# A change to a kernel

A Trainium2 kernel in raw Bass. Each change is traced through the code before it is run; then its result is given, and at the end why.

## The inputs

The reference program's inputs, by name, type and shape:

~~~text
x: float32 [16, 64, 512]
ctx_1024: float32 [16, 1601, 512]
mask_1x1xSxS2_ik0: int32 [1, 1, 64, 1601]
L0_xattn_w_q: float32 [512, 512]
L0_xattn_w_k: float32 [512, 512]
L0_xattn_w_v: float32 [512, 512]
L0_xattn_w_o: float32 [512, 512]
L0_attn_w_qkv: float32 [512, 1536]
L0_attn_b_qkv: float32 [1536]
L0_attn_a_q: float32 [32, 16]
L0_attn_b_q: float32 [16, 32]
L0_attn_a_v: float32 [32, 16]
L0_attn_b_v: float32 [16, 32]
L0_attn_w_proj: float32 [512, 512]
L0_attn_b_proj: float32 [512]
L0_ffn_wg1: float32 [512, 128]
L0_ffn_bg1: float32 [128]
L0_ffn_wg2: float32 [128, 40]
L0_ffn_bg2: float32 [40]
L0_ffn_We: float32 [20, 512, 512]
L0_ffn_be: float32 [20, 512]
~~~

## The kernel

This version passes the check below. Parts that the changes do not touch are left out, as marked.

~~~python
import concourse.bass as bass
from concourse import mybir
from contextlib import ExitStack
class Tally:
    def __init__(self, sem):
        self.sem, self.n = sem, 0
    def on(self, ins):
        self.n += 1
        ins.then_inc(self.sem, 1)
        return ins
def perceiver(nc, t, out):
    f32, f32r, i32, u32 = mybir.dt.float32, mybir.dt.float32r, mybir.dt.int32, mybir.dt.uint32
    ALU, ACT, AX = mybir.AluOpType, mybir.ActivationFunctionType, mybir.AxisListType
    NB, D, T, CW, PW, NC_, E, X8 = 16, 512, 1024, 416, 96, 4, 20, 15
    EPS = 1e-5
    SCALE = 32.0 ** -0.5
    R, X, EARLY, SPLIT, RW = 8, 6, 4, 9, D + 4
    LAST = E + X8
    root = ExitStack()
    with root:
        def sem(name):
            return root.enter_context(nc.semaphore(name))
        def sb(name, shape, dt=f32, es=root):
            return es.enter_context(nc.sbuf_tensor(name, shape, dt))
# ... lines 25 to 30 stand in the diff
        mv = sb("mv", [128, 8, 2])
        rstd = sb("rstd", [128, 8])
        ident = cst[:, 0:128]
        iota20 = cst[:, 160:180]
        acc = sb("acc", [128, NB * 256 + 2 * NB * 8])
        acct = acc[:, 0:NB * 256].rearrange("p (b n) -> p b n", b=NB)
        nm, ls = [acc[:, NB * 256 + j * 128:NB * 256 + (j + 1) * 128].rearrange("p (b h) -> p b h", b=NB)
# ... lines 38 to 47 left out
        qc = sb("qc", [128, 4, T], f32, lasting)
# ... lines 49 to 77 left out
        xu = [sb(f"xu{j}", [128, 4, T], f32r) for j in range(2)]
        wh.append([sb(f"wh1{j}", [128, 4, D], f32r) for j in range(2)])
        bro = sb("bro", [128, D + 4 * 4 + 40])
        g1 = [sb(f"g1{j}", [128, 4, 128], f32r) for j in range(2)]
        gw = sb("gw", [128, 24])
        nbias = sb("nbias", [128, 8])
        bproj, bcol, bg2 = bro[:, 0:D], bro[:, D:D + 16], bro[:, D + 16:D + 36]
        mid = ExitStack()
# ... lines 86 to 92 stand in the diff
        mx2 = sb("mx2", [128, 2, 16], f32, mid)
        ls2 = sb("ls2", [128, 3, 16], f32, mid)
        mid.close()
        xm = sb("xm", [128, 2, D])
        hx = xm[:, :, :].rearrange("p j n -> p (j n)")
        be = sb("be", [E, D])
        hT = sb("hT", [128, T])
# ... lines 100 to 105 left out
        gT = sb("gT", [E, T])
# ... lines 107 to 124 left out
        p2 = [xall[:, 6:8, :].rearrange("p i n -> p (i n)").rearrange("p (t b k) -> p t b k", t=8, b=2), p2b[:, :, :, :]]
        bvr, g1raw = xall[:, 4, :], xall[:, 5, :].rearrange("p (k n) -> p k n", k=4)
        yo = [xm[:, 0, :], xm[:, 1, :], hT[:, 0:D], hT[:, D:T]]
        yga = wr[:, 0:4].rearrange("p r (a c) n -> p (r a) c n", c=2)
        xflat = [v[:, :, :].rearrange("p k n -> p (k n)") for v in xu]
# ... lines 130 to 133 left out
        upper, ones = cs2[:, 0:128], cs2[:, 128:256]
        tri, ks, e128, esh, jg = cs2[0:E, 256:296], cs2[0:E, 300:307], cs2[:, 320:340], cs2[:, 340:360], \
            cs2[0:1, 360:660]
        place_of = cs2[:, 660:676].bitcast(u32).rearrange("p (c i) -> p c i", c=2)
# ... lines 138 to 144 stand in the diff
            """.split()
        S = {n: sem(n) for n in names}
        d_we = [sem(f"d_we{i}") for i in range(R)]
        d_xi = [sem(f"d_xi{i}") for i in range(X)]
# ... lines 149 to 169 left out
        def columns(n):
            return slice(64 + CW * (n % 2), 64 + CW * (n % 2) + CW)
# ... lines 172 to 177 left out
        uses = [("q", m) for m in range(4)] + [("k", g) for g in range(4)] + [("q", 4 + m) for m in range(4)]
        for seg in range(NC_):
            for b in range(NB + 1):
                n = 16 * seg + b
                for g in range(4):
                    if b:
                        uses += [("t", 8 * (n - 1) + 2 * g), ("t", 8 * (n - 1) + 2 * g + 1)]
# ... lines 185 to 191 stand in the diff
        def read_by(what, i):
            if what == "t":
                return S["a_pt" if i % 2 else "v_pt"], i // 2 + 1
            if what == "k":
                return S["v_k" if i % 2 else "a_k"], i // 2 + 1
            return S[{"q": "a_q", "v": "a_v", "e": "v_x1"}[what]], i + 1
        def at(what, i):
            return pb[use_of[what, i] % 4]
        def freed(what, i):
            n = use_of[what, i]
            return [read_by(*use) for use in uses[n - 4:n - 3]] if n >= 4 else []
        def tensor(pe):
# ... lines 204 to 213 left out
            def queries(hf):
                pe.wait_ge(S["v_w"], 1)
                pe.wait_ge(S["v_xt"], 4 * hf + 4)
# ... lines 217 to 243 left out
            def s_part(n, half):
                b = n % 16
                pe.wait_ge(S["a_k"], 2 * n + half + 1)
                pe.wait_ge(S["v_k"], 2 * n + half + 1)
                pe.wait_ge(S["a_q"], 4 * (b // 8) + 4)
                if 2 * n + half:
                    pe.wait_ge(S["v_max"], 8 * n + 4 * half)
# ... lines 251 to 262 left out
            def t_part(n, p8):
                pe.wait_ge(S["g_pn"], 8 * n + p8 + 1)
                for ready in freed("t", 8 * n + p8):
                    pe.wait_ge(*ready)
                turn4(pe, at("t", 8 * n + p8), lambda i4: weight_columns(n, p8, i4)).then_inc(S["p_t"], 1)
            def pv_part(n, half):
                pe.wait_ge(S["v_pt"], 4 * n + 2 * half + 2)
                pe.wait_ge(S["a_pt"], 4 * n + 2 * half + 2)
                if half == 0:
                    pe.wait_ge(S["a_v"], made(n + 1))
                    if n:
                        pe.wait_ge(S["v_o"], n)
                for c in range(2):
                    for i4 in range(4):
                        for j in range(4):
                            g = 2 * half + c
                            last = pe.matmul(turned[32 * j:32 * j + 32, g, :],
                                             vv[:, (13 * (n // 4) + 3 * (n % 4) + i4) % 4, 128 * g + 32 * j:128 * g + 32 * j + 32],
                                             pt[:, j, i4, 64 * c:64 * c + 64], start=(i4 == 0), stop=(i4 == 3))
                last.then_inc(S["p_pv"], 1)
            def spread(n):
                pe.wait_ge(S["v_o"], n)
                for p8 in range(8):
                    half, j = divmod(p8, 4)
                    pe.wait_ge(S["v_dg"], 8 * (n - 16) + p8 + 1)
                    for c in range(2):
                        r = slice(64 * c, 64 * c + 64)
                        last = pe.matmul(scores[32 * j:32 * j + 32, 2 * half + c, 0:64], one32[r, :],
# ... lines 291 to 297 left out
            def early_out(i):
                pe.wait_ge(S["v_h"], i + 1)
                for ready in freed("e", i):
                    pe.wait_ge(*ready)
                out_product(i, oh, at("e", i)).then_inc(S["p_o"], 1)
            def redo():
                pe.drain().then_inc(S["s_redo"], 1)
                for i in range(EARLY):
                    pe.wait_ge(S["s_redo"], REDONE + 4 * i + 2)
                    out_product(i, oh, at("e", i)).then_inc(S["s_redo"], 1)
                pe.wait_ge(S["s_redo"], REDONE + 4 * EARLY)
# ... lines 309 to 322 stand in the diff
                        spread(n - 1)
                    if new:
                        for g in range(4):
# ... lines 326 to 360 left out
            def weight_lora(j, k):
# ... lines 362 to 364 left out
                last.then_inc(S["p_wl"], 1)
# ... lines 366 to 375 left out
            def out_tile(i):
                if i % 2:
                    pe.wait_ge(S["g_h"], i // 2 - 1)
                else:
                    pe.wait_ge(S["v_h"], EARLY + i // 2 - 1)
                pe.wait_ge(*before("o", i))
                project(i, wh[0], pb[bank_of("o", i)]).then_inc(S["p_o"], 1)
            def turn_norm(i):
                pe.wait_ge(S["a_nx"], i + 1)
                if i >= 2:
                    pe.wait_ge(S["v_n2"], i - 1)
                elif i == 1:
                    pe.wait_ge(S["v_wl"], 1)
                turn4(pe, pb[3 + i % 2], lambda k: xall[:, i, k * 128:(k + 1) * 128]).then_inc(S["p_n"], 1)
            def queries2(hf, m):
                pe.wait_ge(S["v_n2"], 4 * hf + 4)
                pe.wait_ge(S["v_wl"], 4)
                pe.wait_ge(*before("qd", 4 * hf + m))
                feature_major(m, hf, wh[1], pb[bank_of("qd", 4 * hf + m)]).then_inc(S["p_qd"], 1)
            def keys2(hf, m):
                pe.wait_ge(S["v_w2"], 1)
                pe.wait_ge(*before("kT", 4 * hf + m))
                feature_major(m, hf, wh[2], pb[bank_of("kT", 4 * hf + m)]).then_inc(S["p_kT"], 1)
            def values2(i):
                pe.wait_ge(S["v_wl"], 8)
                pe.wait_ge(*before("v2", i))
                project(i, wh[1], pb[bank_of("v2", i)]).then_inc(S["p_v2"], 1)
            pe.wait_ge(S["v_o"], NB)
# ... lines 404 to 409 left out
            turn_norm(0)
            turn_norm(1)
            pe.wait_ge(S["d_par"], 32)
            pe.wait_ge(S["v_wl"], 4)
            for c in range(4):
                pe.matmul(pb[6][:, c:c + 1], mbd[:, 0, :], bcol[:, c:c + 1], start=True, stop=True)
            for c in range(4):
                last = pe.matmul(pb[7][:, c * 128:(c + 1) * 128], bcol[:, 8 + c:9 + c].to_broadcast([128, 128]),
                                 mbd[:, 1, :], start=True, stop=True)
            last.then_inc(S["p_bl"], 1)
            out_tile(6)
            turn_norm(2)
            turn_norm(3)
# ... lines 423 to 429 stand in the diff
            for m in range(4):
                pe.wait_ge(*before("wl", 4 + m))
                weight_lora(1, m)
                keys2(0, m)
            for i in range(4):
                values2(i)
            def a_scores(i):
# ... lines 437 to 479 stand in the diff
                if what == "kT":
                    keys2(1, i - 4)
                elif what == "v2":
                    values2(i)
                elif what == "pj":
                    pe.wait_ge(S["v_w2"], 2)
                    pe.wait_ge(S["v_h2"], 2 * i + 2)
                    pe.wait_ge(*before("pj", i))
                    project(i, wh[0], pb[bank_of("pj", i)]).then_inc(S["p_pj"], 1)
                elif what == "n2":
                    pe.wait_ge(S["a_nx"], 8 + i + 1)
                    pe.wait_ge(*before("n2", i))
                    turn4(pe, pb[bank_of("n2", i)], lambda k: xrow[:, i, k * 128:(k + 1) * 128]).then_inc(S["p_n2"], 1)
                else:
                    pe.wait_ge(S["v_g1"], 1)
                    pe.wait_ge(S["v_n2"], 8 + 4 * i + 4)
                    pe.wait_ge(*before("g1", i))
                    for k in range(4):
                        last = mm3(pe, pb[bank_of("g1", i)][:, :], [w[:, k, :] for w in g1],
# ... lines 499 to 540 left out
            def turn_tokens(n):
                if n >= LAST:
                    return
                pe.wait_ge(d_xi[n % X], 16 * (n // X + 1))
                if n >= 2:
                    pe.wait_ge(S["v_xo"], n - 1)
                turn4(pe, pb[5 + n % 2], lambda k: xi[:, n % X, k * 128:(k + 1) * 128]).then_inc(S["p_xo"], 1)
# ... lines 548 to 565 left out
            for j in range(X8):
                guards.append(pe.If(more > j))
# ... lines 568 to 571 left out
        beside = [([("kT", 4)], [("kT", 5)], []), ([("kT", 6)], [("kT", 7)], []),
                  ([("v2", 4)], [("v2", 5)], []), ([("v2", 6)], [("pj", 0)], []),
                  ([("v2", 7)], [("pj", 1)], [("n2", 0)]), ([("pj", 2)], [], [("n2", 1)]),
                  ([("pj", 3)], [], [("n2", 2)]), ([("pj", 4)], [], [("n2", 3)]),
                  ([("pj", 5)], [("g1", 0)], [("n2", 4)]), ([("pj", 6)], [], [("n2", 5)]),
                  ([("pj", 7)], [], [("n2", 6)]), ([], [], [("n2", 7)]), ([], [], [("g1", 1)])]
        STEPS = len(beside)
        ring = [("o", i) for i in range(EARLY, 8)] + [("qd", m) for m in range(8)]
        ring += [use for m in range(4) for use in (("wl", 4 + m), ("kT", m))] + [("v2", i) for i in range(4)]
# ... lines 581 to 593 stand in the diff
                if b == bank[what, i]:
                    return read(*use)
            return S["s_bar"], BARRIER
        def last_of(b):
            return read(*[use for use, at in place if at == b][-1])
# ... lines 599 to 604 left out
        def scalar(act):
            def copy(dst, src):
                return act.activation(dst, src, ACT.Copy)
            def weight_hi(dst, src, arrived):
                act.wait_ge(*arrived)
                copy(dst[0][:, :, :], src).then_inc(S["a_w"], 1)
            def turn_x(i):
# ... lines 612 to 614 left out
                copy(xt[0][:, :, (i % 4) * 128:(i % 4 + 1) * 128], kview(pb[5 + i % 2])).then_inc(S["a_xt"], 1)
            def context(n):
# ... lines 617 to 621 left out
                copy(chi[:, :, columns(n)], craw[:, :, :]).then_inc(S["a_ctx"], 1)
            def k_part(n, g):
# ... lines 624 to 626 left out
                copy(kk[:, g, :], at("k", 4 * n + g)[:, 0:CW]).then_inc(S["a_k"], 1)
            def queries(hf):
                for m in range(4):
                    act.wait_ge(S["p_q"], 4 * hf + m + 1)
                    copy(qc[:, m, hf * 512:(hf + 1) * 512], at("q", 4 * hf + m)[:, :]).then_inc(S["a_q"], 1)
# ... lines 632 to 634 left out
            def redo():
                act.drain().then_inc(S["s_redo"], 1)
                for i in range(EARLY):
                    act.wait_ge(S["s_redo"], REDONE + 4 * i)
                    early_hi(i).then_inc(S["s_redo"], 1)
            def cross(seg):
                for n in range(16 * seg, 16 * seg + NB + 1):
# ... lines 642 to 662 left out
                    def value(j):
# ... lines 664 to 670 left out
                        copy(vv[:, j % 4, :], at("v", j)[:, :]).then_inc(S["a_v"], 1)
                    for g in range(4):
                        if g % 2 == 0:
                            value(made(n) + g // 2)
                        for p8 in (2 * g, 2 * g + 1):
                            b = n - 16 * seg
                            bias = nmn[:, s, p8:p8 + 1] if seg else nm[:, b, p8:p8 + 1]
# ... lines 678 to 687 left out
                    if not seg and 0 <= n - SPLIT < EARLY:
                        act.wait_ge(S["v_o"], 2 * (n - SPLIT) + 2)
                        early_hi(n - SPLIT).then_inc(S["a_h"], 1)
# ... lines 691 to 708 left out
            for seg in range(1, NC_):
                guards.append(act.If(count > seg))
# ... lines 711 to 716 left out
            act.drain().then_inc(S["s_bar"], 1)
            act.wait_ge(S["s_bar"], BARRIER)
            def weight_lora(j, k):
                act.wait_ge(S["p_wl"], 4 * j + k + 1)
# ... lines 721 to 735 stand in the diff
                               bias=bcol[:, 4 + m:5 + m]).then_inc(S["a_kT"], 1)
            def first_hi(i):
                dst = xu[0][:, :, i * 128:(i + 1) * 128].rearrange("p c (b q) -> p c b q", b=2)
                copy(dst, acct[:, 2 * i:2 * i + 2, :].rearrange("p b (c q) -> p c b q", c=4)).then_inc(S["a_h"], 1)
            def norm(n, i, dst):
                act.wait_ge(S["g_r"], n + 1)
                if n == 11:
                    act.wait_ge(S["v_v2"], 8)
# ... lines 744 to 747 left out
                act.activation(dst, x_sb[:, i, :], ACT.Identity, bias=nbias[:, i:i + 1],
                               scale=rstd[:, i:i + 1]).then_inc(S["a_nx"], 1)
            def norm_hi(i):
                act.wait_ge(S["p_n"], i + 1)
                copy(xu[0][:, :, i * 128:(i + 1) * 128], kview(pb[3 + i % 2])).then_inc(S["a_n"], 1)
            for i in range(EARLY, 8):
# ... lines 754 to 763 left out
            norm_hi(0)
            norm_hi(1)
            norm(5, 5, xall[:, 5, :])
# ... lines 767 to 785 stand in the diff
            act.wait_ge(d_raw[0], 80)
            copy(wh[0][0][:, :, :], raw[:, 0]).then_inc(S["a_w2"], 1)
            def we_hi(n):
# ... lines 789 to 795 left out
                else:
                    act.wait_ge(S["p_y"], n - 2)
                copy(wsplit[n % 3][0], wraws[n % R]).then_inc(S["a_we"] if n < E else S["a_wx"], 1)
# ... lines 799 to 805 stand in the diff
                if step < 2:
                    keys2(1, 2 * step)
                if 0 <= step - 4 < 8:
                    norm(8 + step - 4, step - 4, xrow[:, step - 4, 0:D])
                if step < 8:
                    i = step
                    pv = p2[i % 2].rearrange("p t b k -> p (t b k)")
                    act.wait_ge(S["v_sm"], 2 * i + 2)
                    act.activation(pv, pv, ACT.Exp, scale=SCALE).then_inc(S["a_e2"], 1)
                if 0 <= step - 1 < 8:
                    i = step - 1
                    for h in range(2):
                        act.wait_ge(S["p_t2"], 2 * i + h + 1)
                        if i >= 2:
                            act.wait_ge(S["p_a2"], 2 * (i - 2) + 2)
# ... lines 821 to 827 stand in the diff
                    i = step - 2
# ... lines 829 to 836 stand in the diff
                    copy(xu[0][:, :, i * 128:(i + 1) * 128], kview(pb[bank_of("n2", i)])).then_inc(S["a_n2"], 1)
                if step == 3:
                    act.wait_ge(S["d_g1"], 32)
                    copy(g1[0][:, :, :], g1raw).then_inc(S["a_g1"], 1)
# ... lines 841 to 850 left out
            for h in range(2):
                act.wait_ge(S[f"d_s0{h}"], 64)
                copy(xrow[:, 4 * h:4 * h + 4, D:D + 1], mg[:, 4 * h:4 * h + 4, 1:2])
                act.activation(xrow[:, 4 * h:4 * h + 4, D + 1:D + 2].bitcast(u32),
                               place_of[:, 1, 4 * h:4 * h + 4].unsqueeze(2), ACT.Copy).then_inc(S["a_mk"], 1)
            def turn_tokens(n):
# ... lines 857 to 863 left out
                copy(xo[0][:, n % 2], kview(pb[5 + n % 2])).then_inc(S["a_xo"], 1)
            def block_of(n):
# ... lines 866 to 877 left out
                act.wait_ge(d_xi[n % X], 16 * (n // X + 1))
                act.activation(yo[n % 4], pb[3 + n % 2][:, :], ACT.Identity,
                               scale=xi[:, n % X, D:D + 1]).then_inc(S["a_y"], 1)
# ... lines 881 to 891 left out
        def vector(dve):
            own = Tally(S["v_own"])
            def rest(dst, src, hi):
                return dve.tensor_tensor(dst, src, hi.bitcast(f32), ALU.subtract)
            def weight_lo(dst, src, n):
                dve.wait_ge(S["a_w"], n)
                rest(dst[1][:, :, :], src, dst[0][:, :, :]).then_inc(S["v_w"], 1)
# ... lines 899 to 902 left out
            def variance(i, n):
                dve.wait_ge(own.sem, own.n)
                dve.tensor_scalar(rstd[:, i:i + n], mv[:, i:i + n, 1], EPS, None, ALU.add).then_inc(S["v_var"], 1)
# ... lines 906 to 908 left out
            dve.tensor_reduce(cm[:, :], mska, AX.X, ALU.max, apply_absolute_value=True).then_inc(S["v_cap"], 1)
# ... lines 910 to 921 left out
            dve.tensor_reduce(fr[:, :], pb[7][0:4, 0:128], AX.X, ALU.max).then_inc(S["v_ids"], 1)
# ... lines 923 to 944 left out
            def turn_x(i):
                dve.wait_ge(S["a_xt"], i + 1)
                pv, c = kview(pb[5 + i % 2]), slice((i % 4) * 128, (i % 4 + 1) * 128)
                rest(xt[1][:, :, c], pv, xt[0][:, :, c]).then_inc(S["v_xt"], 1)
            def context(n):
# ... lines 950 to 953 left out
                rest(clo[:, :, c], craw[:, :, :], chi[:, :, c]).then_inc(S["v_ctx"], 1)
            def make_cap(seg):
# ... lines 956 to 958 left out
                dve.scalar_tensor_tensor(out=cap[:, :], in0=cap[:, :], scalar=-1e9, in1=excl[:, :], op0=ALU.add,
                                         op1=ALU.add).then_inc(S["v_cap"], 1)
# ... lines 961 to 985 left out
            def o_more(n, b):
# ... lines 987 to 998 left out
                dve.tensor_tensor(by_four(acct[:, b, :]), by_four(acct[:, b, :]), turned, ALU.add).then_inc(S["v_o"], 1)
# ... lines 1000 to 1002 left out
            def early_add(i):
                return dve.tensor_tensor(x_sb[:, i, :], x_sb[:, i, :], at("e", i)[:, :], ALU.add)
            def redo():
                dve.drain().then_inc(S["s_redo"], 1)
                for i in range(EARLY):
                    dve.wait_ge(S["s_redo"], REDONE + 4 * i + 1)
                    early_lo(i).then_inc(S["s_redo"], 1)
                    dve.wait_ge(S["s_redo"], REDONE + 4 * i + 3)
                    early_add(i).then_inc(S["s_redo"], 1)
            def cross(seg):
# ... lines 1013 to 1015 left out
                for n in range(16 * seg, 16 * seg + NB + 1):
                    b, s = n - 16 * seg, n % 2
                    old, new = b > 0, b < NB
                    for g in range(4):
                        if old:
                            p8 = 2 * g
                            dve.wait_ge(S["p_t"], 8 * (n - 1) + p8 + 1)
                            if 2 * (n - 1) + p8 // 4:
                                dve.wait_ge(S["p_pv"], 2 * (n - 1) + p8 // 4)
                            dve.tensor_copy(pt[:, p8 % 4, :, :].rearrange("p a c -> p (a c)"),
# ... lines 1026 to 1041 stand in the diff
                        weight_lo(wh[0], raw[:, 0], 4)
                    for p8 in range(8):
                        if p8 == 4 and b + 1 < NB:
                            context(n + 1)
                            if not seg and 0 <= n - 1 - SPLIT < EARLY:
                                dve.wait_ge(S["a_h"], n - SPLIT)
                                early_lo(n - 1 - SPLIT).then_inc(S["v_h"], 1)
# ... lines 1049 to 1054 left out
                        dve.tensor_tensor_reduce(
                            out=frame(p8), in0=scores[:, p8 % 4, :], in1=cap[:, :], scale=-1.0,
                            scalar=nm[:, b, p8:p8 + 1] if seg else 3e38, op0=ALU.add, op1=ALU.min,
                            accum_out=nmn[:, s, p8:p8 + 1] if seg else nm[:, b, p8:p8 + 1]).then_inc(S["v_max"], 1)
                        if p8 % 2 and seg:
                            c = slice(p8 - 1, p8 + 1)
                            dve.wait_ge(S["v_max"], 8 * n + p8 + 1)
                            dve.tensor_tensor(cor[:, s, c], nmn[:, s, c], nm[:, b, c],
                                              ALU.subtract).then_inc(S["v_cor"], 1)
# ... lines 1064 to 1092 left out
            for j in range(2):
                dve.tensor_tensor(mbd[:, j, :], mbd[:, j, :], ident, ALU.add).then_inc(S["v_lora"], 1)
# ... lines 1095 to 1117 left out
            def stat(i):
                own.on(dve.bn_stats(stats[:, i, :], x_sb[:, i, :]))
                dve.wait_ge(own.sem, own.n)
                own.on(dve.bn_aggr(mv[:, i, :], stats[:, i, :]))
                dve.wait_ge(own.sem, own.n)
                own.on(dve.tensor_scalar(rstd[:, i:i + 1], mv[:, i:i + 1, 1], EPS, None, ALU.add))
                dve.tensor_scalar(nbias[:, i:i + 1], mv[:, i:i + 1, 0], -1.0, None, ALU.mult).then_inc(S["v_r"], 1)
            def first_lo(i):
                dve.wait_ge(S["a_h"], i + 1)
                hi, lo = [v[:, :, i * 128:(i + 1) * 128].rearrange("p c (b q) -> p c b q", b=2) for v in xu]
                rest(lo, acct[:, 2 * i:2 * i + 2, :].rearrange("p b (c q) -> p c b q", c=4), hi).then_inc(S["v_h"], 1)
# ... lines 1129 to 1142 stand in the diff
                rest(xu[1][:, :, c], kview(pb[3 + i % 2]), xu[0][:, :, c]).then_inc(S["v_n2"], 1)
            def weight2(j, n):
                dve.wait_ge(S["a_w2"], n)
                rest(wh[j][1][:, :, :], raw[:, 0], wh[j][0][:, :, :]).then_inc(S["v_w2"], 1)
            def values2(i):
                dve.wait_ge(S["a_bv"], 1)
                dve.wait_ge(S["p_v2"], i + 1)
                dve.tensor_tensor(v2[:, i, :], pb[bank_of("v2", i)][:, :], bvr, ALU.add).then_inc(S["v_v2"], 1)
            def out_add(i):
                dve.wait_ge(S["p_o"], i + 1)
                dve.tensor_tensor(x_sb[:, i, :], x_sb[:, i, :], pb[bank_of("o", i)][:, :], ALU.add).then_inc(S["v_x1"], 1)
                dve.wait_ge(S["v_x1"], i + 1)
# ... lines 1155 to 1167 left out
            norm_lo(0)
            norm_lo(1)
            dve.wait_ge(S["p_bl"], 1)
            dve.tensor_copy(bl[:, :], pb[6][:, 0:4]).then_inc(S["v_bl"], 1)
            out_add(6)
# ... lines 1173 to 1184 stand in the diff
                values2(i)
# ... lines 1186 to 1205 stand in the diff
                for part in beside[step]:
                    for what, i in part:
                        if what == "v2":
                            values2(i)
                if step < 8:
# ... lines 1211 to 1214 left out
                    own.on(dve.tensor_reduce(ls2[:, i % 3, :], p2[i % 2].rearrange("p t b k -> p (t b) k"), AX.X,
                                             ALU.add))
                    dve.wait_ge(own.sem, own.n)
                    dve.reciprocal(ls2[:, i % 3, :], ls2[:, i % 3, :]).then_inc(S["v_rl2"], 1)
                if 0 <= step - 3 < 8:
# ... lines 1220 to 1222 left out
                    dve.tensor_tensor(x_sb[:, i, :], x_sb[:, i, :], pb[bank_of("pj", i)][:, :],
                                      ALU.add).then_inc(S["v_x2"], 1)
                    dve.wait_ge(S["v_x2"], i + 1)
                    stat(i)
                if 0 <= step - 2 < 8:
                    i = step - 2
# ... lines 1229 to 1236 stand in the diff
                    dve.wait_ge(S["a_n2"], i + 1)
                    rest(xu[1][:, :, c], kview(pb[bank_of("n2", i)]), xu[0][:, :, c]).then_inc(S["v_n2"], 1)
                if step == 3:
                    dve.wait_ge(S["a_g1"], 1)
                    rest(g1[1][:, :, :], g1raw, g1[0][:, :, :]).then_inc(S["v_g1"], 1)
            def we_lo(n):
                dve.wait_ge(S["a_we"] if n < E else S["a_wx"], n + 1 if n < E else n - E + 1)
                dve.tensor_tensor(wsplit[n % 3][1], wraws[n % R], wsplit[n % 3][0].bitcast(f32),
                                  ALU.subtract).then_inc(S["v_we"] if n < E else S["v_wx"], 1)
            we_lo(1)
            def chain(ins):
                own.on(ins)
# ... lines 1249 to 1252 left out
            chain(dve.tensor_tensor(pr[:, :, :], lg, bg2.unsqueeze(1).to_broadcast(wide), ALU.add))
            chain(dve.tensor_reduce(sg[:, :], pr[:, :, :], AX.X, ALU.max))
            dve.tensor_tensor(pr[:, :, :], pr[:, :, :], sg[:, :].unsqueeze(2).to_broadcast(wide),
                              ALU.subtract).then_inc(S["v_lg"], 1)
# ... lines 1257 to 1274 left out
            dve.tensor_tensor(sel[:, :, :], m12[:, 0, :, :], m12[:, 1, :, :], ALU.add).then_inc(S["v_sel"], 1)
            dve.wait_ge(S["v_sel"], 1)
            dve.tensor_reduce(pre[:, 8, :], sel[:, :, :].rearrange("p i e -> p e i"), AX.X,
                              ALU.add).then_inc(S["v_pre"], 1)
            dve.memset(pre[:, 0, :], 0.0)
            own.on(dve.tensor_copy(pre[:, 1, :], sel[:, 0, :]))
            for i in range(1, 7):
                dve.wait_ge(own.sem, own.n)
                ins = dve.tensor_tensor(pre[:, i + 1, :], pre[:, i, :], sel[:, i, :], ALU.add)
# ... lines 1284 to 1315 left out
            for hf in range(2):
                dve.wait_ge(S["p_gT"], hf + 1)
                dve.tensor_copy(gT[:, hf * 512:(hf + 1) * 512], pb[5 + hf][0:E, :]).then_inc(S["v_gT"], 1)
            for i in range(8):
                dve.wait_ge(S["p_be"], i + 1)
                dve.tensor_tensor(x_sb[:, i, :], x_sb[:, i, :], pb[i % 3][:, :], ALU.add).then_inc(S["v_y"], 1)
            def turn_tokens(n):
# ... lines 1323 to 1325 left out
                rest(xo[1][:, n % 2], kview(pb[5 + n % 2]), xo[0][:, n % 2]).then_inc(S["v_xo"], 1)
# ... lines 1327 to 1347 left out
            for n, i in enumerate(BY_DVE):
                dve.wait_ge(d_ga[i], 16)
                for c in range(2):
                    if c:
                        dve.wait_ge(S["v_out"], 2 * n + 1)
                    dve.tensor_tensor(x_sb[:, i, :], x_sb[:, i, :], yga[:, i, c, :], ALU.add).then_inc(S["v_out"], 1)
        BY_DVE, BY_POOL = (0, 2, 3, 5, 7), (1, 4, 6)
        def gpsimd(pool):
# ... lines 1356 to 1366 left out
            def redo():
                pool.drain().then_inc(S["s_redo"], 1)
# ... lines 1369 to 1393 left out
            def first_lo(i):
                pool.wait_ge(S["a_h"], i + 1)
                hi, lo = [v[:, :, i * 128:(i + 1) * 128].rearrange("p c (b q) -> p c b q", b=2) for v in xu]
                pool.tensor_tensor(lo, acct[:, 2 * i:2 * i + 2, :].rearrange("p b (c q) -> p c b q", c=4),
                                   hi.bitcast(f32), ALU.subtract).then_inc(S["g_h"], 1)
            own = Tally(S["g_ln"])
            def factors(n, i):
                pool.wait_ge(S["v_r"], n + 1)
                alone(pool.tensor_tensor(rstd[:, i:i + 1], rstd[:, i:i + 1], cst[:, 140:141], ALU.pow))
                pool.tensor_tensor(nbias[:, i:i + 1], nbias[:, i:i + 1], rstd[:, i:i + 1],
                                   ALU.mult).then_inc(S["g_r"], 1)
            first_lo(5)
            factors(0, 0)
            factors(1, 1)
# ... lines 1408 to 1415 stand in the diff
                pool.tensor_tensor(x_sb[:, i, :], x_sb[:, i, :], bproj, ALU.add).then_inc(S["g_xb"], 1)
                pool.wait_ge(S["g_xb"], i + 1)
            for i in range(STEPS - 2):
                if i >= 8:
                    factors(8 + i - 3, i - 3)
                    continue
                pool.wait_ge(S["v_rl2"], i + 1)
                for h in range(2):
                    pv = p2[i % 2][:, 4 * h:4 * h + 4].rearrange("p t b k -> p (t b) k")
                    pool.tensor_tensor(pv, pv, ls2[:, i % 3, 8 * h:8 * h + 8].unsqueeze(2).to_broadcast([128, 8, 64]),
# ... lines 1426 to 1428 left out
                if i >= 6:
                    pool.wait_ge(S["a_we"], 1)
                    pool.wait_ge(d_we[0], 16)
                    for k in (2 * (i - 6), 2 * (i - 6) + 1):
                        ins = pool.tensor_tensor(wsplit[0][1][:, k, :], wraws[0][:, k, :],
                                                 wsplit[0][0][:, k, :].bitcast(f32), ALU.subtract)
# ... lines 1435 to 1438 left out
            pool.tensor_tensor(wsplit[2][1], wraws[2], wsplit[2][0].bitcast(f32), ALU.subtract).then_inc(S["g_we"], 1)
# ... lines 1440 to 1451 left out
            def block_of(n):
                pool.wait_ge(d_xi[n % X], 16 * (n // X + 1))
# ... lines 1454 to 1466 left out
            for n, i in enumerate(BY_POOL):
                pool.wait_ge(d_ga[i], 16)
                for c in range(2):
                    if c:
                        pool.wait_ge(S["g_out"], 2 * n + 1)
                    pool.tensor_tensor(x_sb[:, i, :], x_sb[:, i, :], yga[:, i, c, :], ALU.add).then_inc(S["g_out"], 1)
        cleared = [(7 * j, 7) for j in range(5)]
        Z_ALL = 16 * (4 * len(cleared) + 1)
        def sync(sp):
# ... lines 1476 to 1501 left out
            def cross(seg, chunk):
                if seg == 1:
                    sp.wait_ge(S["p_o"], EARLY)
# ... lines 1505 to 1507 left out
                for b in range(NB - 1):
                    context(16 * seg + b + 1, b + 1, chunk)
                    if seg == 0 and b == 2:
                        sp.wait_ge(S["g_zero"], 1)
                        for first_, n_ in cleared:
                            for k in range(4):
                                sp.dma_start(t["xg"][first_ * 128:(first_ + n_) * 128,
                                                     k * 128:(k + 1) * 128].rearrange("(a p) n -> p a n", p=128),
                                             zero[:, :].unsqueeze(1).to_broadcast([128, n_, 128])).then_inc(
# ... lines 1517 to 1539 left out
            while guards:
                if len(guards) == 1:
                    sp.drain().then_inc(S["s_redo"], 1)
                    sp.wait_ge(S["s_redo"], BARRIER)
                    sp.dma_start(x_sb[:, 0:EARLY, :], xv[0:EARLY].rearrange("i p d -> p i d")).then_inc(S["s_redo"], 16)
# ... lines 1545 to 1549 left out
            sp.wait_ge(S["p_wl"], 4)
# ... lines 1551 to 1571 left out
            sp.wait_ge(S["p_n"], 8)
# ... lines 1573 to 1582 left out
            def load_tokens(n):
# ... lines 1584 to 1587 left out
                if n >= X:
                    sp.wait_ge(S["p_xo"], n - X + 1)
                    sp.wait_ge(d_yo[(n - X) % 4], 16 * ((n - X) // 4 + 1))
# ... lines 1591 to 1623 left out
            for i in range(8):
                sp.dma_start(yga[:, i], t["ys"][0:2 * T, :].rearrange("(c i p) n -> i p c n", c=2, i=8)[i]).then_inc(
# ... lines 1626 to 1639 left out
def kernel(**inputs):
# ... lines 1641 to 1645 left out
    NC, CW, K = 4, 416, 1601
# ... lines 1647 to 1720 left out
~~~

## The check

Each version is built for the chip and then run in the instruction-level simulator with its race detector on. The run must end, and the outputs must be finite and agree with the reference within bounds. A version can fail by a data race, a semaphore race, a deadlock, NaN or inf, wrong values, a read of memory that it has not written, or a refusal by the build. The simulator fills memory that was never written with NaN and refuses most reads of bytes that still belong to an earlier tile. The race detector takes semaphore waits and drains, with what follows from them, as order. Queue order serves between TensorE's matmuls and transposes, except in the row-tile case below; on another engine it does not order a compute instruction's write after an earlier compute instruction's read, whatever the distance. It also counts as data races, when nothing orders them, two engines on one PSUM bank and 32-partition quadrant, reads included; two matmuls from different row tiles of one tiling mode into one bank and quadrant; and two Pool instructions in which different Q7 cores both read or both write the same 16 partitions, the cores being counted from each operand's start partition. A wait on an engine's compute instruction covers its earlier compute instructions. Most reads of SBUF or PSUM bytes last written under another tensor's name are refused, padding included.

## Change 1, to the kernel above

~~~diff
--- before.py
+++ after.py
@@ -25,6 +25,7 @@
         banks = root.enter_context(nc.psum_tensor("bank", [128, 8, 512], f32))
         pb = [banks[:, i, :] for i in range(8)]
         scores, turned = banks[:, 4:8, 0:CW], banks[:, 4:8, CW:CW + 64]
+        scores2, turned2 = banks[:, 4:8, 0:256].rearrange("p j (t k) -> p j t k", t=4), banks[:, 4:6, 256:512]
         cst = sb("cst", [128, 384])
         x_sb = sb("x_sb", [128, 8, D])
         stats = sb("stats", [128, 8, 6])
@@ -86,7 +87,7 @@
         kT = sb("kT", [128, 4, T], f32, mid)
         wh.append([sb(f"wh2{j}", [128, 4, D], f32r, mid) for j in range(2)])
         v2 = sb("v2", [128, 8, D], f32, mid)
-        qd = sb("qd", [128, NB, 4, 128], f32, mid)
+        q2 = sb("q2", [128, 4, T], f32, mid)
         p2b = sb("p2b", [128, 8, 2, 64], f32, mid)
         pt2 = raw[:, 1].rearrange("p k n -> p (k n)").rearrange("p (s t q) -> p s t q", s=2, t=8)
         bl = sb("bl", [128, 4], f32, mid)
@@ -138,7 +139,7 @@
         names = """d_cst d_x0 d_x1 d_ctx d_cap d_z d_raw0 d_raw1 d_par
             v_own p_ids v_ids g_rstd v_mv v_var v_xn p_xt a_xt v_xt a_w v_w p_q a_q g_own g_zero
             a_ctx v_ctx p_k a_k v_k p_v a_v p_s v_max a_exp p_t a_pt v_pt p_pv v_o v_cap v_cor a_cor v_rl g_pn v_dg p_dg  v_lora s_bar
-            a_h v_h g_h p_o v_x1 s_redo v_r g_r g_ln a_nx p_n a_n v_n2 p_wl a_wl v_wl p_bl v_bl a_bv g_qd p_qd a_qd v_qd
+            a_h v_h g_h p_o v_x1 s_redo v_r g_r g_ln a_nx p_n a_n v_n2 p_wl a_wl v_wl p_bl v_bl a_bv p_qd a_qd v_qd
             p_kT a_kT p_v2 v_v2 a_w2 v_w2 g_we g_xb p_sc v_sm a_e2 v_rl2 g_p2 p_t2 a_t2 p_a2 a_h2 v_h2 p_pj v_x2 p_n2 a_n2
             d_g1 d_gate a_g1 v_g1 p_g1 a_gelu p_lg v_lg a_le v_sel v_pre p_cnt v_orep v_slot v_ji
             v_gt p_gT v_gT p_be v_y d_s00 d_s01 d_s1 a_mk g_out a_we v_we a_wx v_wx p_xo a_xo v_xo p_y a_y v_out d_out
@@ -185,7 +186,7 @@
                     if b < NB and n:
                         uses.append(("k", 4 * n + g))
                     if n == NB and not seg:
-                        uses.append(("e", g))
+                        uses += [[("e", 0)], [("e", 1)], [], [("e", 2), ("e", 3)]][g]
                 if b < NB:
                     uses += [("v", j) for j in range(made(n), made(n + 1))]
         use_of = {use: n for n, use in enumerate(uses)}
@@ -309,14 +310,24 @@
             def cross(seg):
                 for n in range(16 * seg, 16 * seg + NB + 1):
                     old, new = n > 16 * seg, n < 16 * seg + NB
+                    if n == NB and not seg:
+                        for p8 in range(4):
+                            t_part(n - 1, p8)
+                            if p8 % 2:
+                                early_out(p8 // 2)
+                        pv_part(n - 1, 0)
+                        for p8 in range(4, 8):
+                            t_part(n - 1, p8)
+                        early_out(2)
+                        pv_part(n - 1, 1)
+                        early_out(3)
+                        continue
                     for g in range(4):
                         if old:
                             t_part(n - 1, 2 * g)
                             t_part(n - 1, 2 * g + 1)
                         if new and n:
                             k_part(n, g)
-                        if n == NB and not seg:
-                            early_out(g)
                         if old and g % 2:
                             pv_part(n - 1, g // 2)
                     if old and seg:
@@ -423,7 +434,9 @@
             out_tile(7)
             for m in range(4):
                 queries2(0, m)
-                turn_norm(EARLY + m)
+                if m < 2:
+                    turn_norm(4 + 2 * m)
+                    turn_norm(5 + 2 * m)
             for m in range(4):
                 queries2(1, m)
             pe.wait_ge(d_raw[1], 48)
@@ -437,43 +450,42 @@
                 if i:
                     pe.wait_ge(S["v_sm"], 2 * i)
                 if i % 4 == 0:
-                    pe.wait_ge(S["a_qd"], 16)
-                    pe.wait_ge(S["v_qd"], 16)
+                    pe.wait_ge(S["a_qd"], 4)
+                    pe.wait_ge(S["v_qd"], 4)
                     pe.wait_ge(S["a_kT"], i + 4)
-                for b2 in range(2):
-                    for g in range(4):
-                        for u in range(2):
-                            r = slice(64 * u, 64 * u + 64)
-                            last = pe.matmul(pb[3 + u][:, (b2 * 4 + g) * 64:(b2 * 4 + g + 1) * 64],
-                                             qd[r, 2 * i + b2, g, :], kT[r, g, (2 * i + b2) * 64:(2 * i + b2 + 1) * 64],
-                                             start=True, stop=True)
-                            if b2 == 1 and g == 3:
-                                last.then_inc(S["p_sc"], 1)
+                if i >= 3:
+                    pe.wait_ge(S["v_h2"], 2 * (i - 3) + 2)
+                for half in range(2):
+                    for b2 in range(2):
+                        for c in range(2):
+                            for j in range(4):
+                                r, n, g = slice(32 * j, 32 * j + 32), 64 * (2 * i + b2), 2 * half + c
+                                last = pe.matmul(scores2[64 * c:64 * c + 64, j, 2 * half + b2, :], q2[r, g, n:n + 64],
+                                                 kT[r, g, n:n + 64], start=True, stop=True)
+                last.then_inc(S["p_sc"], 1)
             def a_turn(i):
                 for h in range(2):
                     pe.wait_ge(S["g_p2"], 2 * i + h + 1)
                     if i:
                         pe.wait_ge(S["a_t2"], 2 * i - 1 + h)
                     for j in range(4):
-                        last = pe.transpose(pb[5 + h][:, j * 128:(j + 1) * 128],
+                        last = pe.transpose(pb[2 + h][:, j * 128:(j + 1) * 128],
                                             p2[i % 2][:, 4 * h + j].rearrange("p b k -> p (b k)"), ident)
                     last.then_inc(S["p_t2"], 1)
             def a_values(i):
                 pe.wait_ge(S["a_t2"], 2 * i + 2)
                 pe.wait_ge(S["v_v2"], i + 1)
-                if i >= 2:
-                    pe.wait_ge(S["v_h2"], 2 * (i - 2) + 2)
-                else:
-                    pe.wait_ge(*last_of(2))
-                c = 256 * (i % 2)
+                pe.wait_ge(S["v_sm"], 2 * min(i + 2, 7) + 2)
+                if i:
+                    pe.wait_ge(S["v_h2"], 2 * (i - 1) + 2)
                 for g in range(4):
                     for j in range(4):
-                        u, e = divmod(j, 2)
+                        half, c = divmod(g, 2)
                         for b2 in range(2):
                             r = slice(64 * b2, 64 * b2 + 64)
-                            last = pe.matmul(pb[(7, 2)[b2]][32 * j:32 * j + 32, c + 64 * g:c + 64 * g + 64],
+                            last = pe.matmul(turned2[32 * j:32 * j + 32, b2, 64 * g:64 * g + 64],
                                              v2[r, i, 128 * g + 32 * j:128 * g + 32 * j + 32],
-                                             pt2[r, i % 2, 2 * g + u, 64 * e:64 * e + 64], start=True, stop=True)
+                                             pt2[r, i % 2, 4 * half + j, 64 * c:64 * c + 64], start=True, stop=True)
                             if g == 3 and j == 3:
                                 last.then_inc(S["p_a2"], 1)
             def dense(what, i):
@@ -581,13 +593,15 @@
         place = [(("wl", k), 4 + k) for k in range(4)] + [(use, n % 3) for n, use in enumerate(ring)]
         place += [(use, n % 2) for n, use in enumerate([use for step in beside for part in step for use in part])]
         bank = dict(place)
-        done = {"wl": ("v_wl", 0), "o": ("v_x1", 0), "qd": ("v_qd", 0), "kT": ("a_kT", 0), "v2": ("v_v2", 0),
+        done = {"wl": ("v_wl", 0), "o": ("v_x1", 0), "kT": ("a_kT", 0), "v2": ("v_v2", 0),
                 "pj": ("v_x2", 0), "n2": ("v_n2", 8), "g1": ("a_gelu", 0)}
         def bank_of(what, i):
             return bank[what, i]
         def read(what, i):
+            if what == "qd":
+                return S["v_qd" if i % 2 else "a_qd"], i // 2 + 1
             name, base = done[what]
-            return S[name], (2 if name == "v_qd" else 1) * (base + i + 1)
+            return S[name], base + i + 1
         def before(what, i):
             n = place.index(((what, i), bank[what, i]))
             for use, b in reversed(place[:n]):
@@ -721,15 +735,11 @@
                 if j:
                     act.wait_ge(S["p_qd"], 8)
                 copy(wh[1][0][:, k, :], pb[bank_of("wl", 4 * j + k)][:, :]).then_inc(S["a_wl"], 1)
-            def diagonal(hf, m):
-                bk = pb[bank_of("qd", 4 * hf + m)]
+            def queries2(hf, m):
                 act.wait_ge(S["p_qd"], 4 * hf + m + 1)
                 act.wait_ge(S["v_bl"], 1)
-                act.wait_ge(S["g_qd"], 4)
-                for r in (0, 2):
-                    p_ = slice(32 * r, 32 * r + 32)
-                    act.activation(qd[p_, 8 * hf:8 * hf + 8, m, 0:64], bk[p_, :].rearrange("p (b q) -> p b q", b=8),
-                                   ACT.Identity, bias=bl[p_, m:m + 1]).then_inc(S["a_qd"], 1)
+                act.activation(q2[:, m, hf * 512:(hf + 1) * 512], pb[bank_of("qd", 4 * hf + m)][:, :], ACT.Identity,
+                               bias=bl[:, m:m + 1]).then_inc(S["a_qd"], 1)
             def keys2(hf, m):
                 act.wait_ge(S["p_kT"], 4 * hf + m + 1)
                 act.activation(kT[:, m, hf * 512:(hf + 1) * 512], pb[bank_of("kT", 4 * hf + m)][:, :], ACT.Identity,
@@ -767,19 +777,18 @@
             norm_hi(2)
             norm_hi(3)
             norm(6, 6, xall[:, 6, :])
-            diagonal(0, 0)
-            norm_hi(4)
             norm(7, 7, xall[:, 7, :])
-            for m in range(1, 4):
-                diagonal(0, m)
-                norm_hi(4 + m)
+            queries2(0, 0)
+            for i in range(4, 8):
+                norm_hi(i)
+            queries2(0, 2)
             act.wait_ge(S["p_n"], 5)
             act.wait_ge(S["p_bl"], 1)
             copy(bvr, pb[7][:, :]).then_inc(S["a_bv"], 1)
             act.wait_ge(d_raw[0], 64)
             copy(wh[2][0][:, :, :], raw[:, 0]).then_inc(S["a_w2"], 1)
-            for m in range(4):
-                diagonal(1, m)
+            for m in (0, 2):
+                queries2(1, m)
             for m in range(4):
                 weight_lora(1, m)
                 keys2(0, m)
@@ -799,7 +808,7 @@
             def gelu(hf):
                 act.wait_ge(S["d_g1"], 32)
                 act.wait_ge(S["p_g1"], hf + 1)
-                act.wait_ge(S["p_sc"], 16)
+                act.wait_ge(S["p_sc"], 8)
                 act.activation(hx[:, hf * 512:(hf + 1) * 512], pb[bank_of("g1", hf)][:, :], ACT.Gelu,
                                bias=gw[:, 20:21]).then_inc(S["a_gelu"], 1)
             for step in range(STEPS):
@@ -821,7 +830,7 @@
                         else:
                             act.wait_ge(S["p_wl"], 8)
                         copy(pt2[:, i % 2, 4 * h:4 * h + 4, :].rearrange("p a c -> p (a c)"),
-                             pb[5 + h][:, :]).then_inc(S["a_t2"], 1)
+                             pb[2 + h][:, :]).then_inc(S["a_t2"], 1)
                 if step < 2:
                     keys2(1, 2 * step + 1)
                 if 0 <= step - 2 < 8:
@@ -829,8 +838,8 @@
                     for b2 in range(2):
                         c = slice(i * 128 + 64 * b2, i * 128 + 64 * b2 + 64)
                         act.wait_ge(S["p_a2"], 2 * i + b2 + 1)
-                        copy(xu[0][:, :, c], pb[(7, 2)[b2]][:, 256 * (i % 2):256 * (i % 2) + 256].rearrange(
-                            "p (g q) -> p g q", g=4)).then_inc(S["a_h2"], 1)
+                        copy(xu[0][:, :, c],
+                             turned2[:, b2, :].rearrange("p (g q) -> p g q", g=4)).then_inc(S["a_h2"], 1)
                 if 0 <= step - 4 < 8:
                     i = step - 4
                     act.wait_ge(S["p_n2"], i + 1)
@@ -1026,16 +1035,19 @@
                                             at("t", 8 * (n - 1) + p8)[:, :]).then_inc(S["v_pt"], 1)
                         if new and n and g % 2:
                             k_part(n, g)
-                        if n == NB and not seg and g:
+                        if n == NB and not seg and g in (1, 2):
                             dve.wait_ge(S["p_o"], g)
                             early_add(g - 1).then_inc(S["v_x1"], 1)
                     if n == NB and not seg:
-                        dve.wait_ge(S["p_o"], EARLY)
-                        early_add(EARLY - 1).then_inc(S["v_x1"], 1)
+                        dve.wait_ge(S["p_o"], 3)
+                        early_add(2).then_inc(S["v_x1"], 1)
                     if old and seg:
                         o_more(n - 1, b - 1)
                     elif old:
                         o_first(n - 1)
+                    if n == NB and not seg:
+                        dve.wait_ge(S["p_o"], 4)
+                        early_add(3).then_inc(S["v_x1"], 1)
                     if not new:
                         break
                     if n == 4:
@@ -1129,14 +1141,11 @@
             def weight_lora(j, k):
                 dve.wait_ge(S["a_wl"], 4 * j + k + 1)
                 rest(wh[1][1][:, k, :], pb[bank_of("wl", 4 * j + k)][:, :], wh[1][0][:, k, :]).then_inc(S["v_wl"], 1)
-            def diagonal(hf, m):
-                bk = pb[bank_of("qd", 4 * hf + m)]
-                dve.wait_ge(S["a_qd"], 8 * hf + 2 * m + 2)
-                for r in (1, 3):
-                    p_ = slice(32 * r, 32 * r + 32)
-                    dve.tensor_scalar(qd[p_, 8 * hf:8 * hf + 8, m, 64:128],
-                                      bk[p_, :].rearrange("p (b q) -> p b q", b=8), bl[p_, m:m + 1], None,
-                                      ALU.add).then_inc(S["v_qd"], 1)
+            def queries2(hf, m):
+                dve.wait_ge(S["p_qd"], 4 * hf + m + 1)
+                dve.wait_ge(S["v_bl"], 1)
+                dve.tensor_scalar(q2[:, m, hf * 512:(hf + 1) * 512], pb[bank_of("qd", 4 * hf + m)][:, :],
+                                  bl[:, m:m + 1], None, ALU.add).then_inc(S["v_qd"], 1)
             def norm_lo(i):
                 dve.wait_ge(S["a_n"], i + 1)
                 c = slice(i * 128, (i + 1) * 128)
@@ -1173,12 +1182,15 @@
             norm_lo(2)
             norm_lo(3)
             out_add(7)
-            for m in range(4):
-                diagonal(0, m)
-                norm_lo(EARLY + m)
+            norm_lo(4)
+            norm_lo(5)
+            queries2(0, 1)
+            norm_lo(6)
+            norm_lo(7)
+            queries2(0, 3)
             weight2(2, 1)
-            for m in range(4):
-                diagonal(1, m)
+            for m in (1, 3):
+                queries2(1, m)
             for k in range(4):
                 weight_lora(1, k)
             for i in range(4):
@@ -1186,20 +1198,16 @@
             weight2(0, 2)
             def a_softmax(i):
                 s = i % 2
-                srcs = [pb[3 + u][:, :].rearrange("p (c k) -> p c k", k=64) for u in range(2)]
-                for u in range(2):
-                    dve.wait_ge(S["p_sc"], 2 * i + u + 1)
-                    own.on(dve.tensor_reduce(mx2[:, s, 8 * u:8 * u + 8], srcs[u], AX.X, ALU.max))
+                dve.wait_ge(S["p_sc"], i + 1)
+                own.on(dve.tensor_reduce(mx2[:, s, :].rearrange("p (j t) -> p j t", j=4), scores2, AX.X, ALU.max))
                 dve.wait_ge(own.sem, own.n)
                 if i >= 2:
                     dve.wait_ge(S["p_t2"], 2 * (i - 2) + 2)
-                for u in range(2):
-                    for b2 in range(2):
-                        last = dve.tensor_tensor(
-                            p2[s][:, u:8:2, b2, :], srcs[u][:, 4 * b2:4 * b2 + 4, :],
-                            mx2[:, s, 8 * u + 4 * b2:8 * u + 4 * b2 + 4].unsqueeze(2).to_broadcast([128, 4, 64]),
-                            ALU.subtract)
-                    last.then_inc(S["v_sm"], 1)
+                mx = mx2[:, s, :].rearrange("p (j h b) -> p j h b", j=4, h=2)
+                for h in range(2):
+                    dve.tensor_tensor(p2[s][:, 4 * h:4 * h + 4, :, :], scores2[:, :, 2 * h:2 * h + 2, :],
+                                      mx[:, :, h, :].unsqueeze(3).to_broadcast([128, 4, 2, 64]),
+                                      ALU.subtract).then_inc(S["v_sm"], 1)
             for step in range(STEPS):
                 if step < 8:
                     a_softmax(step)
@@ -1229,8 +1237,8 @@
                     for b2 in range(2):
                         c = slice(i * 128 + 64 * b2, i * 128 + 64 * b2 + 64)
                         dve.wait_ge(S["a_h2"], 2 * i + b2 + 1)
-                        rest(xu[1][:, :, c], pb[(7, 2)[b2]][:, 256 * (i % 2):256 * (i % 2) + 256].rearrange(
-                            "p (g q) -> p g q", g=4), xu[0][:, :, c]).then_inc(S["v_h2"], 1)
+                        rest(xu[1][:, :, c], turned2[:, b2, :].rearrange("p (g q) -> p g q", g=4),
+                             xu[0][:, :, c]).then_inc(S["v_h2"], 1)
                 if 0 <= step - 4 < 8:
                     i = step - 4
                     c = slice(i * 128, (i + 1) * 128)
@@ -1408,8 +1416,6 @@
             first_lo(7)
             for i in range(2, 8):
                 factors(i, i)
-                if i >= 3 and i < 7:
-                    pool.memset(qd[:, 4 * i - 12:4 * i - 8, :, :], 0.0).then_inc(S["g_qd"], 1)
             pool.wait_ge(S["d_par"], 32)
             for i in range(8):
                 pool.wait_ge(S["a_nx"], i + 1)
~~~

### Trace

1. Hunks in order.
- New PSUM views: `scores2` (banks 4-7, columns 0:256) and `turned2` (banks 4-5, columns 256:512).
- `qd` (32 KiB) becomes `q2` [128,4,T] (16 KiB); `g_qd` is dropped.
- `uses`: "e" entries move. PE `cross` gets its own order at n=16, seg 0.
- PE `turn_norm` 5-7 are issued earlier.
- `a_scores`: 32-row tiles, one `p_sc` per trip. `a_turn`: banks 2,3. `a_values`: `turned2`, new waits.
- `read("qd")` splits by parity.
- ACT `queries2` handles even m; ACT is reordered; `gelu` waits `p_sc` 8; copies read the new banks.
- DVE early adds move; DVE `queries2` handles odd m; new `a_softmax`; `turned2` reads.
- The Pool memsets go.

2. Ring at n=16. With t0..t7 = t120..t127, `uses` reads t0,t1,e0,t2,t3,e1,t4,t5,t6,t7,e2,e3. PE issues t0,t1,e0,t2,t3,e1,pv0,t4..t7,e2,pv1,e3, the same order. `freed` looks four back: t4 waits `v_x1` 1, t7 `v_x1` 2, e2 the DVE copy of t4, e3 the ACT copy of t5. DVE runs copy t0, copy t2, add e0, copy t4 (`p_pv` 31, from pv0), add e1, copy t6, add e2, `o_first(15)`, add e3. Is there a cycle? Add e0 needs only `p_o` 1. Add e1 precedes copy t6, so t7 is released. e2 is issued before pv1, and add e2 comes after copy t6, which pv1 needs. Every wait has an earlier producer, and `v_x1` still reaches 4.

3. `v_o` 16 no longer covers `early_add(3)`. That add reads one of banks 0-3. The first later use of such a bank goes through `before`, which returns `S["s_bar"], BARRIER`; the DVE side of that barrier is left out. In seg 1, k67 waits on e3 through `freed` (`v_x1` 4). In `redo`, e0 and e2 now share a bank, but product i waits `REDONE + 4*i + 2`, which follows add i-1.

4. Query counts. ACT increments `a_qd` for qd 0,2,4,6 and DVE `v_qd` for 1,3,5,7, four each, matching `i // 2 + 1` and the waits of 4 in `a_scores`. Ring banks for n=4..11 are 1,2,0,1,2,0,1,2. qd3 waits `a_qd` 1, qd4 `v_qd` 1, qd7 `a_qd` 3, wl4 `v_qd` 3, kT0 `a_qd` 4, wl5 `v_qd` 4. Each qd bank has one reader only. All [128,4,1024] of `q2` is written under its own name before `a_scores(0)`, so the memsets are not missed. `bl` is read behind `v_bl` 1 on both engines.

5. Norm order. PE: q0, tn4, tn5, q1, tn6, tn7, q2, q3. tn4 needs `a_nx` 5 and `v_n2` 3; tn7 needs `a_nx` 8 and `v_n2` 6. ACT `norm(7)` needs `g_r` 8, which follows `out_add(7)`; that needs only `p_o` 8, issued before q0. DVE: lo4, lo5, q1 (`p_qd` 2, issued after tn5), lo6, lo7, q3. PE q3 needs `a_qd` 1, which ACT gives before `norm_hi(4)`. The chain runs through without a cycle.

6. First use of the new banks. `a_scores(0)` writes banks 4-7. Earlier readers behind `s_bar` are `norm_hi` and `norm_lo` (`v_n2` 8, waited in `queries2(1, m)`; `norm_lo` waits `a_n`), wl0-3 (`v_wl` 4), the `bl` copy from bank 6 (DVE, before `v_qd` 4) and the `bvr` copy from bank 7 (ACT, before `a_qd` 4). A wait on an engine's compute instruction covers its earlier compute instructions, so all are ordered. The removed `last_of(2)` guarded v2 tile 3 (n=23, bank 2). `a_turn(0)` now writes bank 2 behind `g_p2` 1. Pool gives that after `v_rl2` 1, which DVE issues after `values2(3)`, so the order holds by transitivity. Later trips wait `a_t2` `2*i-1+h`, the previous copy of the same bank.

7. Sharing of banks 4 and 5. The Trainium skill, page "PSUM — Partial Sum Buffer", states that two engines on one bank and quadrant collide even at disjoint columns. Can a score access meet a `turned2` access?
- `a_values(0)` waits `v_sm` 6, so softmax(2) has finished reading.
- ACT and DVE read `turned2` after `p_a2`.
- `a_scores(3)` waits `v_h2` 2, which covers `a_h2` 2; softmax(3) follows `p_sc` 4.
- i=4: values wait `v_sm` 14 and `v_h2` 8; `a_scores(7)` waits `v_h2` 10.
- i=5..7 wait `v_sm` 16 and the previous `v_h2`.

Within a trip, `p_a2` `2i+1` fires on the last bank-4 matmul; the only one left writes bank 5. DVE reads bank 4 behind `a_h2` `2i+1` while ACT reads bank 5. No pair overlaps.

8. Can the stronger waits block? `a_values(s-2)` needs softmax(s), hence `a_scores(s)` ahead of it on PE. The PE step loop is left out. With scores first in a step, `a_scores(s)` depends on DVE step s-1 up to `v_h2`, whose producers all lie in PE step s-1 or earlier. Softmax(s) opens DVE step s and needs nothing later. `p_sc` ends at 8, equal to the one printed outside wait, in `gelu`.

9. Row tiles. Score tile j (rows 32j) always writes bank 4+j; value tile b2 (rows 64·b2) always writes bank 4+b2. Within a tiling mode no bank gets two row tiles. The output start 64c and the operand start 32j are multiples of 32, as the Trainium skill, page "TensorE: Matmul & The Clock Gate", requires. Every matmul has `start=True, stop=True`; clearing bits leaves the neighbouring columns' data readable.

10. Values. `scores2[64c+q, j, 2*half+b2, k]` holds head (g=2·half+c, j) of batch 2i+b2, using the same 32 rows of `q2` and `kT`. The max lands as (j, h, b), matching the `mx` view. The subtraction writes `p2[:, 4h+j, b2, k]`. The transpose gives partitions (b2,k) and columns (c,q) in `pt2[.., 4h+j, ..]`, read as `pt2[r, i % 2, 4*half+j, 64*c:64*c+64]` against `v2` columns 128g+32j. The indices agree. The DVE operands have three free dims and one PSUM input each; `v_sm` stays at two per trip.

11. Layout. `mid` shrinks by 16 KiB, so `p2b`, `bl`, `mx2` and `ls2` move down. The first printed successors, `xm`, `be` and `hT` (10 KiB), overlay `kT`, which has not moved, and `gelu` waits for the last score matmul. Apart from `gT`, the remaining allocations are left out. On Pool, consecutive `factors` calls touch different columns from partition 0, each behind `v_r`.

12. No printed line yields a fault. The riskiest new access is the sharing of banks 4-5, closed by `pe.wait_ge(S["v_sm"], 2 * min(i + 2, 7) + 2)` and `pe.wait_ge(S["v_h2"], 2 * (i - 3) + 2)`. The remaining risk lies in unseen lines: overlays on the moved `p2b` and the PE step order. The forecast is a pass.

Verdict before the run: it passes the check (chance of passing: 80 in 100).

### Result

The version passed the check. It also gave the right result on a Trainium2 chip.

## Why change 1 passed

A near version deadlocked:

~~~text
DeadlockException: Deadlock detected!
simulate(): machine quiescent with 42 timeline(s) still parked — deadlock:
  core 0 I-14558: parked on SemWait { wait: SyncWait { sync_type: semaphore, id: 189, ant_name: Some("p_pj"), wait_mode: sem_ge_imm, wait_value: Some(7), wait_reg: None }, receive_overhead_ns: 7 }
  core 0 I-2486: parked on SemWait { wait: SyncWait { sync_type: semaphore, id: 155, ant_name: Some("v_r"), wait_mode: sem_ge_imm, wait_value: Some(15), wait_reg: None }, receive_overhead_ns: 35 }
[cut]
~~~

From that version to this one:

~~~diff
--- before.py
+++ after.py
@@ -809,5 +809,5 @@
                 act.wait_ge(S["d_g1"], 32)
                 act.wait_ge(S["p_g1"], hf + 1)
-                act.wait_ge(S["p_sc"], 16)
+                act.wait_ge(S["p_sc"], 8)
                 act.activation(hx[:, hf * 512:(hf + 1) * 512], pb[bank_of("g1", hf)][:, :], ACT.Gelu,
                                bias=gw[:, 20:21]).then_inc(S["a_gelu"], 1)
~~~

The change alters how often `p_sc` is incremented. Before, `a_scores` gave two increments per trip (`if b2 == 1 and g == 3`, once for each u), 16 over eight trips. Now one `last.then_inc(S["p_sc"], 1)` closes each trip, so the count ends at 8. The rule comes from the code: a wait needs a value that the increments can reach. The line that keeps it right is `act.wait_ge(S["p_sc"], 8)` in `gelu`.

The near version kept 16, so ScalarE parks in `gelu(0)` for ever and `a_gelu` stays 0. In `place` the `beside` uses alternate between banks 0 and 1. `("g1", 0)` is entry 18 (bank 0), `("n2", 4)` 19, `("pj", 6)` 20 (bank 0). So `before("pj", 6)` waits for `a_gelu` 1, TensorE stops, and `p_pj` ends at 6. This fits I-14558, parked on `p_pj` 7, likely VectorE before its add for tile 6. The `stat(6)` after that add gives `v_r` its 15th increment (8 + 6 + 1), which fits I-2486, likely Pool in `factors(14, 6)`. The parked `p_sc` wait is not in the printed part of the message.

`hx` likely overlays `kT`, which the last score matmul reads, but the printed waits already give that order: `gelu(0)` waits `p_g1` 1, that product waits `v_n2` 12, and VectorE gives this increment in step 7 after `a_softmax(7)`, which waits `p_sc` 8. So the wait in `gelu` adds no order of its own and only has to be reachable (removal not run). The other risk, sharing banks 4 and 5, is closed by the `v_sm` and `v_h2` waits in `a_values` and `a_scores`.

The trace in hindsight. Step 8 held the deciding count: `p_sc` ends at 8, equal to the wait in `gelu`; steps 6 and 7 closed banks 2 to 7. Step 12 ranked bank sharing above that count, while the near version failed on the count.

The counts of step 7 hold when recounted. Step 3 is false for bank 3 in saying that the first later use of a bank among 0-3 goes through `before`: `place` holds no use of bank 3, and `turn_norm(0)` writes `pb[3]` without `before`, behind `a_nx` 1, which ScalarE gives after its wait on `s_bar`.

Steps 3, 8 and 11 rested on left-out lines: VectorE's side of `s_bar`, the TensorE step order, the later allocations. The pass settles that these gave no race, deadlock or refused read in the check.

To carry over. When a change alters how many increments a loop gives a semaphore, recount the final value and compare it with every wait on that name, including waits with a literal constant in code far from the loop. A wait above the final count stops its engine, and the printed part of a cut message may show only the downstream waits.
